# A change to a kernel

A Trainium2 kernel in raw Bass. Each change is traced through the code before it is run; then its result is given, and at the end why.

## The inputs

From the reference program:

~~~python
kernel_name = 'mk_seq_postln_d2_jaxref_r8_c25c16'
~~~

The reference program's inputs, by name, type and shape:

~~~text
L0_attn_x: float32 [8, 256, 128]
L0_attn_Wqkv: float32 [128, 384]
L0_attn_bqkv: float32 [384]
L0_attn_Wproj: float32 [128, 128]
L0_attn_bproj: float32 [128]
L0_ffn_W_exp: float32 [128, 512]
L0_ffn_b_exp: float32 [512]
L0_ffn_up_weights: float32 [9, 256, 2, 2]
L0_ffn_up_bias: float32 [512]
L0_ffn_down_weights: float32 [9, 256, 2, 2]
L0_ffn_W_con: float32 [512, 128]
L0_ffn_b_con: float32 [128]
L0_ffn_down_bias: float32 [128]
L1_attn_Wqa: float32 [128, 64]
L1_attn_Wqb: float32 [64, 128]
L1_attn_Wkva: float32 [128, 32]
L1_attn_Wkvb: float32 [32, 64]
L1_attn_Wout: float32 [128, 128]
L1_attn_bout: float32 [128]
L1_ffn_w_gate: int32 [384, 128]
L1_ffn_w_up: int32 [384, 128]
L1_ffn_w_down: int32 [128, 384]
~~~

## The kernel

This version passes the check below. Parts that the changes do not touch are left out, as marked.

~~~python
import numpy as np
import concourse.bass as bass
from concourse import mybir
from contextlib import ExitStack
NB = 8
T = 256
W = 128
P = 128
H = 16
D = W // H
TOK = NB * T
NT = TOK // P
QT = T // P
HU = 512
HC = HU // P
LOW = 7
HS = 384
SC = HS // P
DEQUANT = float(np.float32(1.0 / 127.0))
QLORA, KVLORA, KVH = 64, 32, 4
FT = 512
NF = TOK // FT
FS = FT // P
EPS = 1e-5
SCALE = float(D) ** -0.5
MASKED = -1e30
BATCHES = 2 * NB
HEADS = BATCHES * H
QUADS = HEADS // 4
STRIPS, GROUPS, STRIP = 4, 4, 32
ROWS, MAXROW = D, STRIP - 1
QK_RING, V_RING, E_RING, S_RING = 4, 3, 4, 3
VCOL, VPAD = 32, 264
FAC = 2 ** (LOW + 1) - 2
LEAD = 14
AT_QK, AT_QKIN, AT_ROPE = -42, -28, -34
AT_MT, AT_V, AT_PV = (-6, 2), 6, (12, 20)
AT_T, AT_ATT, AT_PROJ, AT_LN, AT_XT = 22, 24, 26, 28, 32
AT_UP1, AT_DN1, AT_LN1 = (34, 40, 44), 46, 50
AT_UP0, AT_GELU, AT_DN0, AT_LN0, AT_XT0 = (50, 56, 62, 66), 66, (72, 78), 80, 84
BXU, BXD, TURN, JOIN, BV, XB_AT, WF_AT, LATE = (4, 6), 16, 32, 22, 0, 14, 38, -2
FIRST, FINAL = AT_QK, HEADS + 40
STEPS = range(FIRST, FINAL, 2)
FIRST_AT, EARLY, FILL = (FIRST, FIRST, -14, -12), (None, -8, 0), 8
def batch_at(g, offset, layers=(0, 1)):
    b, rest = divmod(g - offset, H)
    return b if rest == 0 and 0 <= b < BATCHES and b // NB in layers else None
def projected_at(g):
    if g in EARLY:
        return EARLY.index(g)
    b = batch_at(g, AT_QK)
    return b if b is not None and b >= len(EARLY) else None
def loads_of(b):
    return b // QK_RING + (1 if b % QK_RING else 0)
def half_at(g, offsets):
    for t in range(2):
        if (b := batch_at(g, offsets[t])) is not None:
            return 2 * b + t
    return None
def tile_at(g, offset):
    n, rest = divmod(g - offset, 2 * H)
    return n if rest == 0 and 0 <= n < NF else None
def block_kernel(nc, x_nat, x_t, ones, wfirst, bfirst, wqk0, wv0, bqk0, bv0, wproj, bproj, u0, d0, fac_u, fac_d, bfw, bup, bcon, bdown,
                 wqa_t, wqb, wkva_t, wkvb, wout, bout, rope_c, rope_s, wi_all, ident, causal, out):
    F32, I32 = mybir.dt.float32, mybir.dt.int32
    ALU = mybir.AluOpType
    ACT = mybir.ActivationFunctionType
    AX = mybir.AxisListType
    ctx = ExitStack()
    with ctx:
        def sb(name, shape, dt=F32):
            return ctx.enter_context(nc.sbuf_tensor(name, shape, dt))
        def sem(name):
            return ctx.enter_context(nc.semaphore(name))
# ... lines 75 to 109 left out
        id32 = sb("id32", [P, P])
# ... lines 111 to 115 left out
        qk = sb("qk", [P, 2, 2, T])
        ry = sb("ry", [P, 2, T])
        rs = sb("rs", [P, 2, T])
        QK = sb("QK", [P, QK_RING, GROUPS, 2, T])
        V = sb("V", [P, V_RING, 4, VPAD])
        mx = sb("mx", [P, 2, QT, 8])
        mt = sb("mt", [8, 2, T])
        masked_s = sb("masked_s", [P, 2, T + P])
        E = sb("E", [P, E_RING, 4, 2 * T])
        O = sb("O", [P, 2, 2, T])
        rec = sb("rec", [P, 4 * QT * 2, 2])
        at = sb("at", [P, QT, W])
        att = sb("att", [P, T])
        NA, N0, N1 = [{"r": sb(f"r_{k}", [P, n, W]), "stats": sb(f"stats_{k}", [P, n, 6]), "mv": sb(f"mv_{k}", [P, n, 2]),
                       "ve": sb(f"ve_{k}", [P, n]), "nm": sb(f"nm_{k}", [P, n]), "rstd": sb(f"rstd_{k}", [P, n]),
                       "ln": sb(f"ln_{k}", [P, 2, n, W])}
                      for k, n in (("a", QT), ("f", FS), ("g", QT))]
        hid0 = sb("hid0", [P, HC, FT])
        hid1 = sb("hid1", [P, 2, SC, T])
        th = sb("th", [P, 2, T])
        gated = sb("gated", [P, 2, T])
        SM = [ctx.enter_context(nc.psum_tensor(f"SM{i}", [P, 512], F32)) for i in range(S_RING)]
        ST = [ctx.enter_context(nc.psum_tensor(f"ST{i}", [P, 512], F32)) for i in range(S_RING)]
        G = [ctx.enter_context(nc.psum_tensor(f"G{i}", [P, 512], F32)) for i in range(2)]
# ... lines 140 to 142 left out
        bv_ps, filled = sem("bv_ps"), sem("filled")
        idle_ready, first_ps, first_out = sem("idle_ready"), sem("first_ps"), sem("first_out")
        path_ready = [sem(f"path_ready{i}") for i in range(2)]
        mid_ready = sem("mid_ready")
        bx_ps, bx_out, bd_ps, bd_out = sem("bx_ps"), sem("bx_out"), sem("bd_ps"), sem("bd_out")
        up_ready, wup_ps, wup_ready, bhid_ready = sem("up_ready"), sem("wup_ps"), sem("wup_ready"), sem("bhid_ready")
        wl1_ps, wl1_ready, wf_ready = sem("wl1_ps"), sem("wl1_ready"), sem("wf_ready")
        pool_chain, dve_chain, act_chain = sem("pool_chain"), sem("dve_chain"), sem("act_chain")
        A = {n: sem(f"a_{n}") for n in (
            "qk_ps", "qk_out", "y_out", "rotated", "v_ps", "v_ready", "sm_ps", "max_done", "mt_ps", "mt_ready",
            "st_ps", "exp_done", "masked", "pv_ps", "t_ps", "at_ready", "att_ps", "att_ready", "proj_ps",
            "res_done", "var_ready", "ln_ready", "xt_ps", "xt_ready", "xb_ready")}
        F0 = {n: sem(f"f0_{n}") for n in (
            "up_ps", "pre_ready", "hid_ready", "down_ps", "res_done", "var_ready", "ln_ready", "xt_ps", "xt_ready", "xb_ready")}
        F1 = {n: sem(f"f1_{n}") for n in (
            "up_ps", "th_ready", "hid_ready", "down_ps", "res_done", "var_ready", "ln_ready")}
        A["o_ready"] = [sem(f"a_o_ready{t}") for t in range(2)]
        qk_in = [sem(f"qk_in{i}") for i in range(QK_RING)]
        ones_in = [sem(f"ones_in{i}") for i in range(QK_RING)]
        m_in = [sem(f"m_in{i}") for i in range(4)]
        swapped = [sem(f"swapped{i}") for i in range(2)]
        stored = [sem(f"stored{i}") for i in range(2)]
        g_bank = {}
        block = ctx.enter_context(nc.Block())
        def over_partitions(vec):
            return vec.rearrange("(a n) -> a n", a=1).broadcast_to([P, W])
        def layer(b):
            return b // NB
        def place(m):
            b, h = divmod(m, H)
            return b, h // STRIPS, h % STRIPS
        @block.sync
        def _(sp):
# ... lines 176 to 179 left out
            sp.dma_start(xt[:, T:TOK], x_t[:, T:TOK]).then_inc(ld["x"], 16)
            sp.dma_start(id32[:, :], ident).then_inc(ld["id"], 16)
            sp.dma_start(wv_sb[:, :], wv0).then_inc(ld["v"], 16)
            loads = [(ld["up"], facs[0][:, :, :], fac_u), (ld["up"], u_sb[:, :, :], u0),
# ... lines 184 to 199 left out
            for g in STEPS:
# ... lines 201 to 203 left out
                if b is not None:
# ... lines 205 to 210 left out
                    else:
                        sp.wait_ge(A["st_ps"], H * (b - QK_RING + 1))
                    for j in range(STRIPS):
                        sp.dma_start(QK[STRIP * j:STRIP * j + ROWS, b % QK_RING, :, :, :], qk[j:P:STRIPS, b % 2, :, :])\
# ... lines 215 to 229 left out
                if (b := batch_at(g - 2, AT_LN1, (1,))) is not None:
                    i = b - NB
                    sp.wait_ge(F1["ln_ready"], i + 1)
                    sp.dma_start(out[:, i * QT:(i + 1) * QT, :], N1["ln"][:, i % 2, :, :]).then_inc(stored[i % 2], 16)
            for i in range(2):
                sp.wait_ge(stored[i], 16 * NB // 2)
        @block.tensor
        def _(pe):
            claims = []
            def claim(task, semaphore, value):
                if len(claims) >= 2:
                    pe.wait_ge(*claims[-2])
                bank = G[len(claims) % 2]
                claims.append((semaphore, value))
                g_bank[task] = bank
                return bank
            def max_scores(m, c):
                b, r, j = place(m)
                if c == 1:
                    if b == 0 and j == 0:
                        pe.wait_ge(first_out, 2 * (r + 1))
                    elif m % H == 0:
                        pe.wait_ge(qk_in[b % QK_RING], 16 * STRIPS * loads_of(b))
                    if m >= S_RING:
                        pe.wait_ge(A["max_done"], m - S_RING + 1)
# ... lines 255 to 263 left out
            def exp_scores(m, c):
                b, r, j = place(m)
                if c == 0:
# ... lines 267 to 271 left out
                    if m >= S_RING:
                        pe.wait_ge(A["exp_done"], m - S_RING + 1)
                    else:
                        pe.wait_ge(filled, m + FILL - S_RING + 1)
# ... lines 276 to 279 left out
                if c == 1:
                    ins.then_inc(A["st_ps"], 1)
            def filler(m, c):
                j = m % STRIPS
                rows = slice(STRIP * j, STRIP * j + MAXROW)
                if c == 0 and m >= S_RING - FILL:
                    pe.wait_ge(filled, m + FILL - S_RING + 1)
                ins = nc.tensor.matmul(ST[m % S_RING][:, c * T:(c + 1) * T], QK[rows, 0, 0, 1, c * P:(c + 1) * P],
                                       QK[rows, 0, 0, 0, :], start=True, stop=True)
                if c == 1:
                    ins.then_inc(filled, 1)
            def scores(g):
                for long in range(2):
                    for m in (g + LEAD, g + LEAD + 1):
                        if 0 <= m < HEADS:
                            max_scores(m, 1 - long)
                    for m in (g, g + 1):
                        if 0 <= m < HEADS:
                            exp_scores(m, long)
                        elif -FILL <= m < 0:
                            filler(m, long)
# ... lines 301 to 303 left out
            for g in STEPS:
# ... lines 305 to 331 left out
                for r in range(GROUPS):
                    if g == FIRST_AT[r]:
# ... lines 334 to 341 left out
                        ins.then_inc(first_ps, 1)
                if (n := half_at(g, AT_MT)) is not None:
                    bank = claim(("mt", n), A["mt_ready"], n + 1)
                    if n == 0:
                        pe.wait_ge(ld["id"], 16)
                    pe.wait_ge(A["max_done"], 8 * (n + 1))
                    for q in range(QT):
                        ins = nc.tensor.transpose(bank[0:8, q * P:(q + 1) * P], mx[:, n % 2, q, :], id32[:, :])
                    ins.then_inc(A["mt_ps"], 1)
                if (b := batch_at(g, AT_T)) is not None:
                    bank = claim(("t", b), A["at_ready"], b + 1)
                    for t in range(2):
                        pe.wait_ge(A["o_ready"][t], b + 1)
                    for q in range(QT):
                        for t in range(2):
                            ins = nc.tensor.transpose(bank[:, (2 * q + t) * P:(2 * q + t + 1) * P],
                                                      O[:, b % 2, t, q * P:(q + 1) * P], id32[:, :])
                    ins.then_inc(A["t_ps"], 1)
                for c in range(HC):
                    if (n := tile_at(g, AT_UP0[c])) is not None:
                        bank = claim(("up0", n, c), F0["pre_ready"], HC * n + c + 1)
                        if c == 0:
                            pe.wait_ge(A["xt_ready"], 2 * (n + 1))
                            if n == 0:
                                pe.wait_ge(wup_ready, 1)
                        nc.tensor.matmul(bank[:, :], wup[:, c * P:(c + 1) * P], xt[:, n * FT:(n + 1) * FT],
                                         start=True, stop=True).then_inc(F0["up_ps"], 1)
                for c in range(SC):
# ... lines 370 to 380 left out
                for half_tile in range(2):
                    if (n := tile_at(g, AT_DN0[half_tile])) is not None:
# ... lines 383 to 392 left out
                        ins.then_inc(F0["down_ps"], 1)
                if (b := batch_at(g, AT_DN1, (1,))) is not None:
                    i = b - NB
                    bank = claim(("dn1", i), F1["res_done"], i + 1)
                    pe.wait_ge(F1["hid_ready"], SC * (i + 1))
                    for q in range(QT):
                        for c in range(SC):
                            ins = nc.tensor.matmul(bank[:, q * W:(q + 1) * W], hid1[:, i % 2, c, q * P:(q + 1) * P],
                                                   wf[:, 2, c * W:(c + 1) * W], start=(c == 0), stop=(c == SC - 1))
                    ins.then_inc(F1["down_ps"], 1)
                if (b := batch_at(g, AT_ATT)) is not None:
                    bank = claim(("att", b), A["att_ready"], b + 1)
                    pe.wait_ge(A["at_ready"], b + 1)
                    for q in range(QT):
                        ins = nc.tensor.transpose(bank[:, q * P:(q + 1) * P], at[:, q, :], id32[:, :])
                    ins.then_inc(A["att_ps"], 1)
                if (b := batch_at(g, AT_PROJ)) is not None:
                    bank = claim(("proj", b), A["res_done"], b + 1)
                    pe.wait_ge(A["att_ready"], b + 1)
                    if b == 0:
                        pe.wait_ge(ld["bv"], 32)
                    elif b == NB:
                        pe.wait_ge(ld["next"], 64)
                    for q in range(QT):
                        ins = nc.tensor.matmul(bank[:, q * P:(q + 1) * P], att[:, q * P:(q + 1) * P],
                                               (wproj_sb if layer(b) == 0 else wout_sb)[:, :], start=True, stop=True)
                    ins.then_inc(A["proj_ps"], 1)
                if (b := batch_at(g, AT_XT)) is not None:
                    bank = claim(("xt", b), A["xt_ready"], b + 1)
# ... lines 422 to 424 left out
                    ins.then_inc(A["xt_ps"], 1)
                if (n := tile_at(g, AT_XT0)) is not None:
                    bank = claim(("xt0", n), F0["xt_ready"], n + 1)
                    pe.wait_ge(F0["ln_ready"], n + 1)
                    for s in range(FS):
                        ins = nc.tensor.transpose(bank[:, s * P:(s + 1) * P], N0["ln"][:, n % 2, s, :], id32[:, :])
                    ins.then_inc(F0["xt_ps"], 1)
                if (n := half_at(g, AT_PV)) is not None:
                    b, t = divmod(n, 2)
                    bank = claim(("pv", n), A["o_ready"][t], b + 1)
                    if layer(b) == 0:
                        pe.wait_ge(A["exp_done"], 8 * (n + 1))
                    else:
                        pe.wait_ge(A["masked"], 4 * (n - 2 * NB + 1))
                    if t == 0:
                        pe.wait_ge(A["v_ready"], b + 1)
                    for e in range(2):
                        for k in range(QT):
                            q0 = k * P if layer(b) == 1 else 0
                            for j in range(STRIPS):
                                col = VPAD * 2 * k + 256 * e + VCOL * (STRIPS * t + j)
                                values = V[:, b % V_RING, :, :].rearrange("p x c -> p (x c)")[:, col:col + VCOL]
                                ins = nc.tensor.matmul(bank[VCOL * j:VCOL * (j + 1), q0:T], values,
                                                       E[:, (2 * n + e) % E_RING, j, k * T:(k + 1) * T - q0],
                                                       start=(e == 0 and k == 0), stop=(e == 1 and k == QT - 1))
                    ins.then_inc(A["pv_ps"], 1)
                if g == BV:
                    bank = claim("bv", bproj_ready, 1)
                    pe.wait_ge(bv_ready, 1)
                    pe.wait_ge(ld["bv"], 32)
                    nc.tensor.matmul(bank[:, 0:W], bv_all[:, :], wproj_sb[:, :], start=True, stop=True).then_inc(bv_ps, 1)
                if g == JOIN:
                    bank = claim("join", wl1_ready, 1)
                    pe.wait_ge(ld["l1"], 64)
                    nc.tensor.matmul(bank[:, 0:W], wqa_sb[:, :], wqb_sb[:, :], start=True, stop=True)
                    nc.tensor.matmul(bank[:, W:3 * W], wkva_sb[:, :], wkvb_sb[:, :], start=True, stop=True).then_inc(wl1_ps, 1)
                for i in range(2):
                    if g == BXU[i]:
# ... lines 463 to 483 left out
        def _(act):
# ... lines 485 to 488 left out
            for g in STEPS:
                for m in (g, g + 1):
                    if 0 <= m < HEADS:
                        a, j = divmod(m, 4)
                        b = m // H
                        act.wait_ge(A["st_ps"], m + 1)
                        if a >= E_RING:
                            act.wait_ge(A["pv_ps"], (a - E_RING) // 2 + 1)
                        n = 2 * T if layer(b) == 0 else T + P
                        act.activation(E[:, a % E_RING, j, 0:n], ST[m % S_RING][:, 0:n], ACT.Exp, scale=SCALE)\
                            .then_inc(A["exp_done"], 1)
                if (n := half_at(g, AT_MT)) is not None:
                    act.wait_ge(A["mt_ps"], n + 1)
                    if n >= 2:
                        act.wait_ge(m_in[(n - 2) % 4], 16 * ((n - 2) // 4 + 1))
                    act.activation(mt[:, n % 2, :], g_bank["mt", n][0:8, 0:T], ACT.Copy).then_inc(A["mt_ready"], 1)
                for c in range(SC):
                    if (b := batch_at(g, AT_UP1[c], (1,))) is not None:
                        i = SC * (b - NB) + c
                        act.wait_ge(F1["up_ps"], i + 1)
                        if i >= 2:
                            act.wait_ge(F1["hid_ready"], i - 1)
                        act.activation(th[:, i % 2, :], g_bank["up1", b - NB, c][:, 0:T], ACT.Tanh, scale=0.5)\
                            .then_inc(F1["th_ready"], 1)
                if (b := batch_at(g, AT_ATT)) is not None:
                    act.wait_ge(A["att_ps"], b + 1)
                    if b:
                        act.wait_ge(A["proj_ps"], b)
                    act.activation(att[:, :], g_bank["att", b][:, 0:T], ACT.Copy).then_inc(A["att_ready"], 1)
                if (b := batch_at(g, AT_XT)) is not None:
                    act.wait_ge(A["xt_ps"], b + 1)
                    x0 = (b % NB) * T
                    act.activation(xt[:, x0:x0 + T], g_bank["xt", b][:, 0:T], ACT.Copy).then_inc(A["xt_ready"], 1)
                if (n := tile_at(g, AT_XT0)) is not None:
                    act.wait_ge(F0["xt_ps"], n + 1)
                    act.activation(xt[:, n * FT:(n + 1) * FT], g_bank["xt0", n][:, :], ACT.Copy).then_inc(F0["xt_ready"], 1)
                for r in range(GROUPS):
                    if g == FIRST_AT[r]:
# ... lines 527 to 532 left out
                if (b := projected_at(g)) is not None:
                    act.wait_ge(A["qk_ps"], b)
                    if layer(b) == 0:
                        if b >= 3:
                            act.wait_ge(qk_in[(b - 2) % QK_RING], 16 * STRIPS * loads_of(b - 2))
                        elif b == 1:
                            act.wait_ge(ld["qk"], 32)
# ... lines 540 to 542 left out
                    else:
                        if b > NB:
                            act.wait_ge(A["rotated"], b - NB)
                        act.activation(ry[:, :, :], g_bank["qk", b][:, :].rearrange("p (s t) -> p s t", s=2), ACT.Copy)\
                            .then_inc(A["y_out"], 1)
                if (b := batch_at(g, AT_V)) is not None:
                    act.wait_ge(A["v_ps"], b + 1)
                    if b >= V_RING:
                        act.wait_ge(A["pv_ps"], 2 * (b - V_RING + 1))
                    elif b == 0:
                        act.wait_ge(v_clean, 3)
                    values = V[:, b % V_RING, :, 0:256].rearrange("p x (s c) -> p x s c", c=VCOL)[:, :, :, 0:D]
                    act.activation(values, g_bank["v", b][:, 0:T].rearrange("p (x s d) -> p x s d", x=4, d=D), ACT.Copy)\
                        .then_inc(A["v_ready"], 1)
                if (n := half_at(g, AT_PV)) is not None:
                    b, t = divmod(n, 2)
                    if t == 0:
                        act.wait_ge(A["pv_ps"], n + 1)
                        if b >= 2:
                            act.wait_ge(A["t_ps"], b - 1)
                        act.activation(O[:, b % 2, t, :], g_bank["pv", n][:, 0:T], ACT.Copy).then_inc(A["o_ready"][t], 1)
                if (n := tile_at(g, AT_GELU)) is not None:
                    act.wait_ge(F0["pre_ready"], HC * (n + 1))
                    act.activation(hid0[:, :, :], hid0[:, :, :], ACT.Gelu).then_inc(F0["hid_ready"], 1)
                if g == JOIN:
                    act.wait_ge(wl1_ps, 1)
                    act.activation(wl1[:, :, :], g_bank["join"][:, 0:3 * W].rearrange("p (s w) -> p s w", s=3), ACT.Copy)\
                        .then_inc(wl1_ready, 1)
                for i in range(2):
                    if g == BXU[i]:
                        act.wait_ge(bx_ps, i + 1)
                        act.activation(up[0][:, 2 * i:2 * i + 2, :],
                                       g_bank["bxu", i][:, 0:2 * (W + 1)].rearrange("p (c w) -> p c w", c=2), ACT.Copy).then_inc(bx_out, 1)
                if g == BXD:
                    act.wait_ge(bd_ps, 1)
                    act.activation(down[:, :, :], g_bank["bxd"][:, :].rearrange("p (c w) -> p c w", c=HC), ACT.Copy).then_inc(bd_out, 1)
                if g == TURN:
                    act.wait_ge(wup_ps, 1)
                    act.activation(wup[:, :], g_bank["turn"][:, :], ACT.Copy).then_inc(wup_ready, 1)
        @block.vector
        def _(dve):
            links = [0]
            def link(ins):
                links[0] += 1
                ins.then_inc(dve_chain, 1)
                dve.wait_ge(dve_chain, links[0])
            def statistics(N, first, n, var_ready):
                for s in range(first, first + n):
                    ins = nc.vector.bn_stats(N["stats"][:, s, :], N["r"][:, s, :])
                link(ins)
                for s in range(first, first + n):
                    ins = nc.vector.bn_aggr(N["mv"][:, s, :], N["stats"][:, s, :])
                ins.then_inc(var_ready, 1)
            nc.vector.memset(idle[:, :], 0.0).then_inc(idle_ready, 1)
            nc.vector.memset(V[:, :, :, :], 0.0).then_inc(v_clean, 1)
            dve.wait_ge(v_clean, 1)
            for e in range(2):
# ... lines 600 to 603 left out
            for g in STEPS:
                for m in (g + LEAD, g + LEAD + 1):
# ... lines 606 to 617 left out
                    else:
                        if m == NB * H:
                            dve.wait_ge(ld["rope"], 48)
                        if m >= NB * H + 2:
                            dve.wait_ge(A["max_done"], m - 1)
                        for q, lo, hi in ((1, 0, T), (0, T, T + P)):
                            ins = nc.vector.tensor_tensor_reduce(
                                out=masked_s[:, m % 2, lo:hi], in0=bank[:, lo:hi], in1=mask_sb[:, T + lo - hi:T], scale=-1.0,
                                scalar=3.0e38, op0=ALU.add, op1=ALU.min, accum_out=mx[:, n % 2, q, i:i + 1])
                    ins.then_inc(A["max_done"], 1)
                if (b := batch_at(g, AT_PV[1])) is not None:
                    dve.wait_ge(A["pv_ps"], 2 * (b + 1))
                    if b >= 2:
                        dve.wait_ge(A["t_ps"], b - 1)
                    nc.vector.tensor_copy(O[:, b % 2, 1, :], g_bank["pv", 2 * b + 1][:, 0:T]).then_inc(A["o_ready"][1], 1)
                if (b := batch_at(g, AT_T)) is not None:
                    dve.wait_ge(A["t_ps"], b + 1)
                    found = g_bank["t", b][:, :].rearrange("p (x c) -> p x c", c=VCOL)
                    link(nc.vector.reciprocal(rec[:, :, :], found[:, :, 2 * D:2 * D + 2]))
                    if b:
                        dve.wait_ge(A["att_ps"], b)
                    nc.vector.tensor_tensor(at[:, :, :].rearrange("p q (x e d) -> p (q x) e d", e=2, d=D),
                                            found[:, :, 0:2 * D].rearrange("p x (e d) -> p x e d", d=D),
                                            rec[:, :, :].unsqueeze(3).broadcast_to([P, 16, 2, D]), ALU.mult).then_inc(A["at_ready"], 1)
                for c in range(HC):
                    if (n := tile_at(g, AT_UP0[c])) is not None:
                        if n == 0 and c == 0:
                            dve.wait_ge(bhid_ready, 1)
                        if n and c == 0:
                            dve.wait_ge(F0["down_ps"], 2 * n)
                        dve.wait_ge(F0["up_ps"], HC * n + c + 1)
                        nc.vector.tensor_scalar(hid0[:, c, :], g_bank["up0", n, c][:, :], bhid[:, c:c + 1], None, ALU.add)\
                            .then_inc(F0["pre_ready"], 1)
                for c in range(SC):
# ... lines 652 to 675 left out
                if (b := batch_at(g, AT_DN1, (1,))) is not None:
# ... lines 677 to 681 left out
                    nc.vector.tensor_tensor(N1["r"][:, :, :], g_bank["dn1", i][:, 0:T].rearrange("p (q w) -> p q w", q=QT),
                                            xb[:, QT * i:QT * (i + 1), :], ALU.add).then_inc(F1["res_done"], 1)
                    dve.wait_ge(F1["res_done"], i + 1)
                    statistics(N1, 0, QT, F1["var_ready"])
                if (b := batch_at(g, AT_PROJ)) is not None:
                    dve.wait_ge(A["proj_ps"], b + 1)
                    if b == 0:
                        dve.wait_ge(xb0_ready, 1)
                    if layer(b) == 1 and b % 2 == 0:
                        dve.wait_ge(F0["xb_ready"], (b - NB) // 2 + 1)
                    if b:
                        dve.wait_ge(A["ln_ready"], b)
                    x0 = QT * (b % NB)
                    nc.vector.tensor_tensor(NA["r"][:, :, :], g_bank["proj", b][:, 0:T].rearrange("p (q w) -> p q w", q=QT),
                                            xb[:, x0:x0 + QT, :], ALU.add).then_inc(A["res_done"], 1)
                    dve.wait_ge(A["res_done"], b + 1)
                    statistics(NA, 0, QT, A["var_ready"])
                if g == BV - 2:
                    dve.wait_ge(ld["id"], 16)
                    dve.wait_ge(ld["bvc"], 16)
                    nc.vector.tensor_scalar(bv_all[:, :], id32[:, :], 0.0, bv_sb[:, 0:1], ALU.mult, ALU.add).then_inc(bv_ready, 1)
                if g == BV:
                    dve.wait_ge(bv_ps, 1)
                    nc.vector.tensor_tensor(bproj_sb[:, :], g_bank["bv"][:, 0:W], bproj_sb[:, :], ALU.add).then_inc(bproj_ready, 1)
        @block.gpsimd
        def _(pool):
            links = [0]
            def link(ins):
                links[0] += 1
                ins.then_inc(pool_chain, 1)
                pool.wait_ge(pool_chain, links[0])
            def normalise(N, n, parity, ln_ready):
                nc.gpsimd.tensor_scalar(N["nm"][:, :], N["mv"][:, :, 0], -1.0, 0.0, ALU.mult, ALU.add)
                link(nc.gpsimd.tensor_scalar(N["ve"][:, :], N["mv"][:, :, 1], 1.0, EPS, ALU.mult, ALU.add))
                link(nc.gpsimd.tensor_tensor(N["rstd"][:, :], N["ve"][:, :], half[:, 0:n], ALU.pow))
                for s in range(n):
                    ins = nc.gpsimd.tensor_scalar(N["ln"][:, parity, s, :], N["r"][:, s, :], N["nm"][:, s:s + 1],
                                                  N["rstd"][:, s:s + 1], ALU.add, ALU.mult)
                ins.then_inc(ln_ready, 1)
# ... lines 721 to 733 left out
            def mix(src, dst, c, stage, n, done):
                def weight(i, chunks=slice(0, HC)):
                    w = bfw_sb[:, c, stage, i, chunks].unsqueeze(2)
                    return w.broadcast_to([P, w.shape[1], n])
                nc.gpsimd.tensor_tensor(own[:, :, 0:n], src, weight(0), ALU.mult)
                pairs = (slice(0, HC, 2), slice(1, HC, 2)) if stage == 0 else (slice(0, 2), slice(2, HC))
                for here, there in (pairs, pairs[::-1]):
                    ins = nc.gpsimd.tensor_tensor(other[:, here, 0:n], src[:, there], weight(1, here), ALU.mult)
                link(ins)
                ins = nc.gpsimd.tensor_tensor(dst, own[:, :, 0:n], other[:, :, 0:n], ALU.add)
                ins.then_inc(done, 1)
            nc.gpsimd.memset(half[:, :], -0.5).then_inc(half_ready, 1)
            for i in range(1, QK_RING):
                nc.gpsimd.memset(QK[:, i, :, :, :], 0.0).then_inc(zeros_ready, 1)
            for g in STEPS:
                if NB * H <= g - 4 < HEADS and g % 4 == 0:
                    a = g // 4 - 1
                    pool.wait_ge(A["exp_done"], 4 * (a + 1))
                    for c in (0, T):
                        e = E[:, a % E_RING, :, c:c + P]
                        nc.gpsimd.affine_select(out=e, in_=e, pattern=[[0, 4], [1, P]], compare_op=ALU.is_ge,
                                                fill=0.0, base=0, channel_multiplier=-1).then_inc(A["masked"], 1)
                if (b := batch_at(g, AT_ROPE, (1,))) is not None:
                    if b == NB:
                        pool.wait_ge(ld["rope"], 48)
                    i = b - NB
                    pool.wait_ge(swapped[b % 2], 32 * (i // 2 + 1))
                    pool.wait_ge(qk_in[(b - 2) % QK_RING], 16 * STRIPS * loads_of(b - 2))
                    nc.gpsimd.tensor_tensor(ry[:, :, :], ry[:, :, :], ropec_sb[:, :, :], ALU.mult)
                    link(nc.gpsimd.tensor_tensor(rs[:, :, :], rs[:, :, :], ropes_sb[:, :, :], ALU.mult))
                    nc.gpsimd.tensor_tensor(qk[:, b % 2, :, :], ry[:, :, :], rs[:, :, :], ALU.add).then_inc(A["rotated"], 1)
                if (b := batch_at(g, AT_LN)) is not None:
                    if b == 0:
                        pool.wait_ge(half_ready, 1)
                    pool.wait_ge(A["var_ready"], b + 1)
                    if b >= 2:
                        pool.wait_ge(A["xt_ps"], b - 1)
                    normalise(NA, QT, b % 2, A["ln_ready"])
                    pool.wait_ge(A["ln_ready"], b + 1)
                    dst, src = xb[:, QT * (b % NB):QT * (b % NB + 1), :], NA["ln"][:, b % 2, :, :]
                    if layer(b) == 0:
                        if b == 0:
                            pool.wait_ge(bnext_ready, 1)
                        nc.gpsimd.tensor_tensor(dst, src, bcon_sb[:, :].unsqueeze(1).broadcast_to([P, QT, W]), ALU.add)\
                            .then_inc(A["xb_ready"], 1)
                    else:
                        nc.gpsimd.tensor_scalar(dst, src, 1.0, 0.0, ALU.mult, ALU.add).then_inc(A["xb_ready"], 1)
                if (n := tile_at(g, AT_LN0)) is not None:
                    pool.wait_ge(F0["var_ready"], 2 * (n + 1))
                    if n >= 2:
                        pool.wait_ge(F0["xt_ps"], n - 1)
                    normalise(N0, FS, n % 2, F0["ln_ready"])
                    pool.wait_ge(F0["ln_ready"], n + 1)
                    nc.gpsimd.tensor_tensor(xb[:, FS * n:FS * (n + 1), :], N0["ln"][:, n % 2, :, :],
                                            bout_sb[:, :].unsqueeze(1).broadcast_to([P, FS, W]), ALU.add).then_inc(F0["xb_ready"], 1)
                if (b := batch_at(g, AT_LN1, (1,))) is not None:
                    i = b - NB
                    pool.wait_ge(F1["var_ready"], i + 1)
                    if i >= 2:
                        pool.wait_ge(stored[i % 2], 16 * (i // 2))
                    normalise(N1, QT, i % 2, F1["ln_ready"])
                if g == BXU[0] - 2:
                    pool.wait_ge(ld["up"], 32)
                    paths(0)
                if g == XB_AT:
                    pool.wait_ge(ld["xb"], 16)
                    pool.wait_ge(bproj_ready, 1)
                    nc.gpsimd.tensor_tensor(xb[:, :, :], xb[:, :, :], bproj_sb[:, :].unsqueeze(1).broadcast_to([P, NT, W]), ALU.add)\
                        .then_inc(xb0_ready, 1)
                    pool.wait_ge(ld["next"], 64)
                    nc.gpsimd.tensor_tensor(bcon_sb[:, :], bcon_sb[:, :], bdown_sb[:, :], ALU.add).then_inc(bnext_ready, 1)
                if g == BXD - 4:
                    pool.wait_ge(ld["bf"], 64)
                    paths(1)
                    mix(d_sb[:, :, :], up[1][:, :, 0:W], 1, 1, W, mid_ready)
                    pool.wait_ge(mid_ready, 1)
                    mix(up[1][:, :, 0:W], d_sb[:, :, :], 1, 0, W, mid_ready)
                if g == BXD + 2:
                    pool.wait_ge(mid_ready, 2)
                    pool.wait_ge(bx_out, 2)
                    mix(up[0][:, :, :], up[1][:, :, :], 0, 0, W + 1, up_ready)
                    pool.wait_ge(up_ready, 1)
                    mix(up[1][:, :, :], up[0][:, :, :], 0, 1, W + 1, up_ready)
                    pool.wait_ge(up_ready, 2)
                    nc.gpsimd.tensor_tensor(bhid[:, :], up[0][:, :, W], bup_sb[:, :], ALU.add).then_inc(bhid_ready, 1)
                if g == WF_AT:
                    pool.wait_ge(ld["gate"], 16)
                    for j, scale in ((slice(0, 2), 1.0), (slice(2, 3), 0.5)):
                        nc.gpsimd.tensor_scalar(wf[:, j, :], wi[:, j, :], scale * DEQUANT, 0.0, ALU.mult, ALU.add)\
                            .then_inc(wf_ready, 1)
def _features():
    d, h = np.meshgrid(np.concatenate([np.arange(0, D, 2), np.arange(1, D, 2)]), np.arange(H), indexing="ij")
    return d.ravel(), h.ravel()
def _value_order():
    e, s, j, d = (x.ravel() for x in np.meshgrid(np.arange(2), np.arange(2), np.arange(STRIPS), np.arange(D), indexing="ij"))
    s2, j2, e2, d2 = (x.ravel() for x in np.meshgrid(np.arange(2), np.arange(STRIPS), np.arange(2), np.arange(D), indexing="ij"))
    return (8 * s + 4 * e + j, d), (8 * s2 + 4 * e2 + j2) * D + d2
def _constants():
    d, _ = _features()
    inv = (1.0 / np.float32(10000.0) ** (np.arange(0, D, 2, dtype=np.float32) / np.float32(D))).astype(np.float32)
    freqs = np.outer(np.arange(T, dtype=np.float32), inv).astype(np.float32)
    c = np.cos(freqs).astype(np.float32).T[d // 2]
    s = np.sin(freqs).astype(np.float32).T[d // 2] * np.where(d % 2 == 0, -1.0, 1.0).astype(np.float32)[:, None]
    i = np.arange(P)
    later = np.where(i[None, :] > i[:, None], np.float32(MASKED), np.float32(0.0))
    return {
        "ones": np.ones((STRIPS, GROUPS, T), np.float32),
        "rope_c": np.stack([c, c], 1), "rope_s": np.stack([s, s], 1),
        "ident": np.eye(P, dtype=np.float32), "causal": np.concatenate([np.zeros_like(later), later], 1).astype(np.float32),
    }
# ... lines 844 to 856 left out
def _pair_layout(up_weights, down_weights):
    f = np.arange(HU)
    out = np.empty((HU, 2, 2, 2), np.float32)
    for i in range(2):
        s = LOW + i
        k, j = (f >> (s + 1) << s) + f % (1 << s), f >> s & 1
        out[:, 0, i, 0], out[:, 0, i, 1] = up_weights[s, k, j, j], up_weights[s, k, j, 1 - j]
        out[:, 1, i, 0], out[:, 1, i, 1] = down_weights[s, k, j, j], down_weights[s, k, 1 - j, j]
    return out.reshape(HC, P, 2, 2, 2).transpose(1, 2, 3, 4, 0)
# ... lines 866 to 904 left out
_ORDER = ["x_nat", "x_t", "ones", "wfirst", "bfirst", "wqk0", "wv0", "bqk0", "bv0", "wproj", "bproj", "u0", "d0", "fac_u", "fac_d", "bfw", "bup", "bcon",
          "bdown", "wqa_t", "wqb", "wkva_t", "wkvb", "wout", "bout", "rope_c", "rope_s", "wi_all", "ident", "causal"]
def kernel(**inputs):
    import concourse.bacc as bacc
    from concourse.bass_utils import run_bass_kernel_spmd
    arrays = _arrays({k: np.asarray(v) for k, v in inputs.items()})
    arrays = {k: np.ascontiguousarray(arrays[k]) for k in _ORDER}
    nc = bacc.Bacc("TRN2", target_bir_lowering=False, num_devices=1)
    args = [nc.dram_tensor(k, v.shape, mybir.dt.from_np(v.dtype), kind="ExternalInput").ap() for k, v in arrays.items()]
    out = nc.dram_tensor("out", (P, NT, W), mybir.dt.float32, kind="ExternalOutput").ap()
    block_kernel(nc, *args, out)
    res = run_bass_kernel_spmd(nc, [arrays], core_ids=[0]).results[0]["out"]
    return res.transpose(1, 0, 2).reshape(NB, T, W)
~~~

## The check

Each version is built for the chip and then run in the instruction-level simulator with its race detector on. The run must end, and the outputs must be finite and agree with the reference within bounds. A version can fail by a data race, a semaphore race, a deadlock, NaN or inf, wrong values, a read of memory that it has not written, or a refusal by the build. The simulator fills memory that was never written with NaN and refuses most reads of bytes that still belong to an earlier tile.

## Change 1, to the kernel above

~~~diff
--- before.py
+++ after.py
@@ -30,16 +30,16 @@
 STRIPS, GROUPS, STRIP = 4, 4, 32
 ROWS, MAXROW = D, STRIP - 1
 QK_RING, V_RING, E_RING, S_RING = 4, 3, 4, 3
-VCOL, VPAD = 32, 264
+VCOL, VPAD, BLOCK = 32, 264, 32
 FAC = 2 ** (LOW + 1) - 2
 LEAD = 14
 AT_QK, AT_QKIN, AT_ROPE = -42, -28, -34
 AT_MT, AT_V, AT_PV = (-6, 2), 6, (12, 20)
-AT_T, AT_ATT, AT_PROJ, AT_LN, AT_XT = 22, 24, 26, 28, 32
-AT_UP1, AT_DN1, AT_LN1 = (34, 40, 44), 46, 50
+AT_NORM, AT_ATT, AT_PROJ, AT_LN, AT_XT = 22, 24, 26, 28, 32
+AT_UP1, AT_DN1, AT_LN1 = (34, 40, 44), 46, 56
 AT_UP0, AT_GELU, AT_DN0, AT_LN0, AT_XT0 = (50, 56, 62, 66), 66, (72, 78), 80, 84
 BXU, BXD, TURN, JOIN, BV, XB_AT, WF_AT, LATE = (4, 6), 16, 32, 22, 0, 14, 38, -2
-FIRST, FINAL = AT_QK, HEADS + 40
+FIRST, FINAL = AT_QK, HEADS + 44
 STEPS = range(FIRST, FINAL, 2)
 FIRST_AT, EARLY, FILL = (FIRST, FIRST, -14, -12), (None, -8, 0), 8
 def batch_at(g, offset, layers=(0, 1)):
@@ -122,9 +122,9 @@
         mt = sb("mt", [8, 2, T])
         masked_s = sb("masked_s", [P, 2, T + P])
         E = sb("E", [P, E_RING, 4, 2 * T])
-        O = sb("O", [P, 2, 2, T])
-        rec = sb("rec", [P, 4 * QT * 2, 2])
-        at = sb("at", [P, QT, W])
+        turned = sb("turned", [P, 2, T])
+        rec = sb("rec", [P, 2 * T // BLOCK, 2])
+        at = sb("at", [P, 2, T // BLOCK, 2 * D])
         att = sb("att", [P, T])
         NA, N0, N1 = [{"r": sb(f"r_{k}", [P, n, W]), "stats": sb(f"stats_{k}", [P, n, 6]), "mv": sb(f"mv_{k}", [P, n, 2]),
                        "ve": sb(f"ve_{k}", [P, n]), "nm": sb(f"nm_{k}", [P, n]), "rstd": sb(f"rstd_{k}", [P, n]),
@@ -150,13 +150,12 @@
         pool_chain, dve_chain, act_chain = sem("pool_chain"), sem("dve_chain"), sem("act_chain")
         A = {n: sem(f"a_{n}") for n in (
             "qk_ps", "qk_out", "y_out", "rotated", "v_ps", "v_ready", "sm_ps", "max_done", "mt_ps", "mt_ready",
-            "st_ps", "exp_done", "masked", "pv_ps", "t_ps", "at_ready", "att_ps", "att_ready", "proj_ps",
+            "st_ps", "exp_done", "masked", "pv_ps", "turned", "rec_ready", "at_ready", "att_ready", "proj_ps",
             "res_done", "var_ready", "ln_ready", "xt_ps", "xt_ready", "xb_ready")}
         F0 = {n: sem(f"f0_{n}") for n in (
             "up_ps", "pre_ready", "hid_ready", "down_ps", "res_done", "var_ready", "ln_ready", "xt_ps", "xt_ready", "xb_ready")}
         F1 = {n: sem(f"f1_{n}") for n in (
             "up_ps", "th_ready", "hid_ready", "down_ps", "res_done", "var_ready", "ln_ready")}
-        A["o_ready"] = [sem(f"a_o_ready{t}") for t in range(2)]
         qk_in = [sem(f"qk_in{i}") for i in range(QK_RING)]
         ones_in = [sem(f"ones_in{i}") for i in range(QK_RING)]
         m_in = [sem(f"m_in{i}") for i in range(4)]
@@ -348,15 +347,6 @@
                     for q in range(QT):
                         ins = nc.tensor.transpose(bank[0:8, q * P:(q + 1) * P], mx[:, n % 2, q, :], id32[:, :])
                     ins.then_inc(A["mt_ps"], 1)
-                if (b := batch_at(g, AT_T)) is not None:
-                    bank = claim(("t", b), A["at_ready"], b + 1)
-                    for t in range(2):
-                        pe.wait_ge(A["o_ready"][t], b + 1)
-                    for q in range(QT):
-                        for t in range(2):
-                            ins = nc.tensor.transpose(bank[:, (2 * q + t) * P:(2 * q + t + 1) * P],
-                                                      O[:, b % 2, t, q * P:(q + 1) * P], id32[:, :])
-                    ins.then_inc(A["t_ps"], 1)
                 for c in range(HC):
                     if (n := tile_at(g, AT_UP0[c])) is not None:
                         bank = claim(("up0", n, c), F0["pre_ready"], HC * n + c + 1)
@@ -400,12 +390,6 @@
                             ins = nc.tensor.matmul(bank[:, q * W:(q + 1) * W], hid1[:, i % 2, c, q * P:(q + 1) * P],
                                                    wf[:, 2, c * W:(c + 1) * W], start=(c == 0), stop=(c == SC - 1))
                     ins.then_inc(F1["down_ps"], 1)
-                if (b := batch_at(g, AT_ATT)) is not None:
-                    bank = claim(("att", b), A["att_ready"], b + 1)
-                    pe.wait_ge(A["at_ready"], b + 1)
-                    for q in range(QT):
-                        ins = nc.tensor.transpose(bank[:, q * P:(q + 1) * P], at[:, q, :], id32[:, :])
-                    ins.then_inc(A["att_ps"], 1)
                 if (b := batch_at(g, AT_PROJ)) is not None:
                     bank = claim(("proj", b), A["res_done"], b + 1)
                     pe.wait_ge(A["att_ready"], b + 1)
@@ -431,7 +415,7 @@
                     ins.then_inc(F0["xt_ps"], 1)
                 if (n := half_at(g, AT_PV)) is not None:
                     b, t = divmod(n, 2)
-                    bank = claim(("pv", n), A["o_ready"][t], b + 1)
+                    bank = claim(("pv", n), A["turned"], n + 1)
                     if layer(b) == 0:
                         pe.wait_ge(A["exp_done"], 8 * (n + 1))
                     else:
@@ -510,11 +494,6 @@
                             act.wait_ge(F1["hid_ready"], i - 1)
                         act.activation(th[:, i % 2, :], g_bank["up1", b - NB, c][:, 0:T], ACT.Tanh, scale=0.5)\
                             .then_inc(F1["th_ready"], 1)
-                if (b := batch_at(g, AT_ATT)) is not None:
-                    act.wait_ge(A["att_ps"], b + 1)
-                    if b:
-                        act.wait_ge(A["proj_ps"], b)
-                    act.activation(att[:, :], g_bank["att", b][:, 0:T], ACT.Copy).then_inc(A["att_ready"], 1)
                 if (b := batch_at(g, AT_XT)) is not None:
                     act.wait_ge(A["xt_ps"], b + 1)
                     x0 = (b % NB) * T
@@ -554,13 +533,6 @@
                     values = V[:, b % V_RING, :, 0:256].rearrange("p x (s c) -> p x s c", c=VCOL)[:, :, :, 0:D]
                     act.activation(values, g_bank["v", b][:, 0:T].rearrange("p (x s d) -> p x s d", x=4, d=D), ACT.Copy)\
                         .then_inc(A["v_ready"], 1)
-                if (n := half_at(g, AT_PV)) is not None:
-                    b, t = divmod(n, 2)
-                    if t == 0:
-                        act.wait_ge(A["pv_ps"], n + 1)
-                        if b >= 2:
-                            act.wait_ge(A["t_ps"], b - 1)
-                        act.activation(O[:, b % 2, t, :], g_bank["pv", n][:, 0:T], ACT.Copy).then_inc(A["o_ready"][t], 1)
                 if (n := tile_at(g, AT_GELU)) is not None:
                     act.wait_ge(F0["pre_ready"], HC * (n + 1))
                     act.activation(hid0[:, :, :], hid0[:, :, :], ACT.Gelu).then_inc(F0["hid_ready"], 1)
@@ -625,20 +597,18 @@
                                 out=masked_s[:, m % 2, lo:hi], in0=bank[:, lo:hi], in1=mask_sb[:, T + lo - hi:T], scale=-1.0,
                                 scalar=3.0e38, op0=ALU.add, op1=ALU.min, accum_out=mx[:, n % 2, q, i:i + 1])
                     ins.then_inc(A["max_done"], 1)
-                if (b := batch_at(g, AT_PV[1])) is not None:
-                    dve.wait_ge(A["pv_ps"], 2 * (b + 1))
-                    if b >= 2:
-                        dve.wait_ge(A["t_ps"], b - 1)
-                    nc.vector.tensor_copy(O[:, b % 2, 1, :], g_bank["pv", 2 * b + 1][:, 0:T]).then_inc(A["o_ready"][1], 1)
-                if (b := batch_at(g, AT_T)) is not None:
-                    dve.wait_ge(A["t_ps"], b + 1)
-                    found = g_bank["t", b][:, :].rearrange("p (x c) -> p x c", c=VCOL)
-                    link(nc.vector.reciprocal(rec[:, :, :], found[:, :, 2 * D:2 * D + 2]))
+                if (b := batch_at(g, AT_NORM)) is not None:
+                    dve.wait_ge(A["turned"], 2 * (b + 1))
                     if b:
-                        dve.wait_ge(A["att_ps"], b)
-                    nc.vector.tensor_tensor(at[:, :, :].rearrange("p q (x e d) -> p (q x) e d", e=2, d=D),
-                                            found[:, :, 0:2 * D].rearrange("p x (e d) -> p x e d", d=D),
-                                            rec[:, :, :].unsqueeze(3).broadcast_to([P, 16, 2, D]), ALU.mult).then_inc(A["at_ready"], 1)
+                        dve.wait_ge(A["at_ready"], b)
+                    found = turned[:, :, :].rearrange("p t (x c) -> p (t x) c", c=BLOCK)
+                    nc.vector.reciprocal(rec[:, :, :], found[:, :, 2 * D:2 * D + 2]).then_inc(A["rec_ready"], 1)
+                if (b := batch_at(g, AT_ATT)) is not None:
+                    dve.wait_ge(A["at_ready"], b + 1)
+                    if b:
+                        dve.wait_ge(A["proj_ps"], b)
+                    nc.vector.transpose(att[:, :].rearrange("p (x t c) -> p x t c", t=2, c=2 * D), at[:, :, :, :].rearrange("p t x c -> p x t c"))\
+                        .then_inc(A["att_ready"], 1)
                 for c in range(HC):
                     if (n := tile_at(g, AT_UP0[c])) is not None:
                         if n == 0 and c == 0:
@@ -696,6 +666,12 @@
                                             xb[:, x0:x0 + QT, :], ALU.add).then_inc(A["res_done"], 1)
                     dve.wait_ge(A["res_done"], b + 1)
                     statistics(NA, 0, QT, A["var_ready"])
+                if (n := half_at(g, AT_PV)) is not None:
+                    b, t = divmod(n, 2)
+                    dve.wait_ge(A["pv_ps"], n + 1)
+                    if b:
+                        dve.wait_ge(A["at_ready"], b)
+                    nc.vector.transpose(turned[:, t, :], g_bank["pv", n][:, 0:T]).then_inc(A["turned"], 1)
                 if g == BV - 2:
                     dve.wait_ge(ld["id"], 16)
                     dve.wait_ge(ld["bvc"], 16)
@@ -753,6 +729,15 @@
                         e = E[:, a % E_RING, :, c:c + P]
                         nc.gpsimd.affine_select(out=e, in_=e, pattern=[[0, 4], [1, P]], compare_op=ALU.is_ge,
                                                 fill=0.0, base=0, channel_multiplier=-1).then_inc(A["masked"], 1)
+                if (b := batch_at(g, AT_NORM)) is not None:
+                    pool.wait_ge(A["rec_ready"], b + 1)
+                    if b:
+                        pool.wait_ge(A["att_ready"], b)
+                    found = turned[:, :, :].rearrange("p t (x c) -> p (t x) c", c=BLOCK)
+                    nc.gpsimd.tensor_tensor(at[:, :, :, :].rearrange("p t x (e d) -> p (t x) e d", d=D),
+                                            found[:, :, 0:2 * D].rearrange("p x (e d) -> p x e d", d=D),
+                                            rec[:, :, :].unsqueeze(3).broadcast_to([P, 2 * T // BLOCK, 2, D]), ALU.mult)\
+                        .then_inc(A["at_ready"], 1)
                 if (b := batch_at(g, AT_ROPE, (1,))) is not None:
                     if b == NB:
                         pool.wait_ge(ld["rope"], 48)
@@ -826,7 +811,7 @@
     return d.ravel(), h.ravel()
 def _value_order():
     e, s, j, d = (x.ravel() for x in np.meshgrid(np.arange(2), np.arange(2), np.arange(STRIPS), np.arange(D), indexing="ij"))
-    s2, j2, e2, d2 = (x.ravel() for x in np.meshgrid(np.arange(2), np.arange(STRIPS), np.arange(2), np.arange(D), indexing="ij"))
+    j2, s2, e2, d2 = (x.ravel() for x in np.meshgrid(np.arange(STRIPS), np.arange(2), np.arange(2), np.arange(D), indexing="ij"))
     return (8 * s + 4 * e + j, d), (8 * s2 + 4 * e2 + j2) * D + d2
 def _constants():
     d, _ = _features()
~~~

### Trace

1. The diff in order.
 - Constants: BLOCK=32 added, AT_T becomes AT_NORM (22), AT_LN1 50→56, FINAL HEADS+40→HEADS+44.
 - Buffers: O [P,2,2,256] goes, `turned` [P,2,256] comes, `rec` becomes [P,16,2], `at` becomes [P,2,8,16].
 - Semaphores: t_ps, att_ps and both o_ready go; turned and rec_ready come.
 - PE: the "t" and "att" transposes and their bank claims go; pv is released by `turned`.
 - ACT: the att copy and the O copy of half 0 go.
 - DVE: the O copy, PSUM reciprocal and multiply go. A reciprocal from `turned`, a transpose into `att` and a transpose out of the pv bank come.
 - Pool: a multiply into `at` comes.
 - Host: `_value_order` swaps the loops s2 and j2.

2. Layout out of PV. Output rows 32j..32j+31 hold the 32 V columns of strip j: e=0 values 0..7, e=1 values 8..15, denominators 16 and 17. The 256 columns are tokens. `nc.vector.transpose(turned[:, t, :], bank[:, 0:T])` works on 32×32 blocks, as the Trainium skill's VectorE page states of the DVE transpose, each within its own 32 partitions. So turned[32j+i, t, 32x+c] = row 32j+c, token 32x+i. Is every input row written? `bank[VCOL*j:VCOL*(j+1), q0:T]` with start on k=0, where q0=0, covers 32 rows × 256 columns for each j, and V is zeroed whole. Every element read is written.

3. Normalisation shapes. `found` is "p t (x c) -> p (t x) c": 2·8=16 blocks of 32. found[:, :, 16:18] is [P,16,2], equal to rec. Pool output "p t x (e d) -> p (t x) e d" is [P,16,2,8]; in0 and the broadcast rec are the same. Operands are all SBUF, so Pool touches no PSUM. Denominator e multiplies values e, as before. Layer 1 masks only later keys, so each token keeps its diagonal term and the denominator is not zero.

4. Second transpose. Input `at` as "p x t c": strides x 16, t 128, c 1; 32 consecutive elements are (t,c) of one x. Output att column 32x+... is contiguous. So att[32j+16t+8e+d, 32x+i] = at[32j+i, t, x, 8e+d]. Features run j,t,e,d and columns are tokens, in order. The proj matmul reads att[:, q*128:...] as lhsT, which needs feature partitions and token columns. The order j2,s2,e2,d2 with head 8·s2+4·e2+j2 matches; the old order t,j,e,d matched the old line in the same way. The application to wproj, bv0 and wout is in `_arrays`, left out.
 Both sides have 256 elements per partition and three free dims, the last of size 16. The Trainium skill does not say whether the transpose takes a block spread over two dims, nor names fp32 explicitly. Nothing printed refuses it, but it stays a risk.

5. Is `turned` overwritten early? For b=1, t=0, g=28: DVE waits at_ready≥1, incremented by Pool at g=22 after its read of b=0. The reciprocal's read of b=0 finished before rec_ready=1, which Pool waited on. For b=15 the wait is at_ready≥15, from g=246; the transpose is at g=252. For b=0 nothing precedes. Closed by `dve.wait_ge(A["at_ready"], b)`.

6. Reads of new data. Reciprocal b waits turned≥2(b+1): both halves, also needed on the same engine since the drain does not make a read after write safe. Pool waits rec_ready≥b+1, which follows that wait, so both rec and turned are ordered. DVE's att transpose waits at_ready≥b+1; PE proj waits att_ready≥b+1. All closed.

7. Overwrites. `rec` b: DVE waits at_ready≥b, so Pool has read b-1. `at` b: Pool waits att_ready≥b, so DVE has read b-1. `att` b: DVE waits proj_ps≥b, so PE has read b-1. Single-slot buffers, all three closed.

8. PSUM claims. pv claim n is released at turned≥n+1; the DVE transposes run in n order (steps 12, 20, 28, ..., 260), values 1..32. Removing two claims per batch changes parity, but `claim` recomputes bank and wait from the list. Readers use g_bank under the same task. No remaining printed line uses g_bank "t" or "att".

9. Could DVE's late place for the pv transpose form a cycle? pv steps are g≡4 mod 8. One-off claims after pv in program order are at 0, 4, 6, 16, 22 and 32 in the printed constants; the first pv is at 12, so none shares its step. The second claim after pv waits for turned, in a later step. DVE at step 12 first needs maxima and any UP1 result, whose PE work uses claims before pv. ACT and DVE waits there name the same or earlier steps. The exact place of `scores(g)` is left out; no same-step claim depends on turned.

10. Pool cycle. At g=22 Pool waits rec_ready 1, from DVE at the same step before any wait on Pool's new work. At g=24 DVE waits at_ready 1, from Pool at 22. Pool before that runs the mixes at 12 and 18 and XB at 14, which wait on ACT steps ≤16, loads and DVE step 0. A middle trip b=8: rec at 150, at at 150, att at 152, proj at 154. Pool's LN for b-1 at 140 waits var_ready from DVE step 138. Last: 262, 264, 266. No backward wait.

11. Moving LN1 to 56. i=0: DN1 at 174, LN1 at 184, store at 186; next DN1 at 190. The N1 overwrite guard is in left out lines, but a wait on the LN1 of 184 is met before 190. Pool i=2 at 216 waits stored[0]≥16, issued at 186. Last b=15: LN1 at 296, store at 298. STEPS ends at 298 because FINAL is 300. Final waits of 64 per stored: four stores each, met.

12. Waits removed with the old blocks. PE loses at_ready and o_ready; its claims, att_ready, exp_done/masked and v_ready guard its operands. The id32 load is still waited for at mt n=0, before later transposes. ACT loses att_ps, t_ps and proj_ps; its V writes wait pv_ps, E writes wait pv_ps, xt writes wait xt_ps, and matmuls complete in order. DVE loses t_ps and pv_ps 2(b+1), replaced by pv_ps≥n+1. The mx guard is partly left out.

13. Weighing. No order or value fault follows from printed lines. The riskiest new access is the overwrite of single-buffered `turned` while Pool may read it; `dve.wait_ge(A["at_ready"], b)` closes it. The remaining doubt is the split-block transpose operand and the unseen host arrays. The forecast is a pass.

Verdict before the run: it passes the check (chance of passing: 80 in 100).

### Result

The version passed the check.

## Why change 1 passed

A near version deadlocked:

~~~text
DeadlockException: Deadlock detected!
simulate(): machine quiescent with 5 timeline(s) still parked — deadlock:
  Core 0: SP is stuck at I-6274 (UnconditionalBranch, just after kernel.py:232): stored1 (Sem203) is 48 and must be >= 64. Everything found on this core that adds to it has run; SP I-283 (DMACopy, kernel.py:232) is the last in program order.
  Core 0: PE is stuck at I-6282 (EventSemaphore, just after kernel.py:390): barrier_Pool_Activation_PE_DVE_SP_release (Sem97) is 0 and must be >= 1. PL I-6289 (EventSemaphore) would add 4, but comes 1 instruction after I-6288, where PL is stuck.
[cut]
~~~

From that version to this one:

~~~diff
--- before.py
+++ after.py
@@ -40,5 +40,5 @@
 AT_UP0, AT_GELU, AT_DN0, AT_LN0, AT_XT0 = (50, 56, 62, 66), 66, (72, 78), 80, 84
 BXU, BXD, TURN, JOIN, BV, XB_AT, WF_AT, LATE = (4, 6), 16, 32, 22, 0, 14, 38, -2
-FIRST, FINAL = AT_QK, HEADS + 40
+FIRST, FINAL = AT_QK, HEADS + 44
 STEPS = range(FIRST, FINAL, 2)
 FIRST_AT, EARLY, FILL = (FIRST, FIRST, -14, -12), (None, -8, 0), 8
@@ -598,10 +598,4 @@
                                 scalar=3.0e38, op0=ALU.add, op1=ALU.min, accum_out=mx[:, n % 2, q, i:i + 1])
                     ins.then_inc(A["max_done"], 1)
-                if (n := half_at(g, AT_PV)) is not None:
-                    b, t = divmod(n, 2)
-                    dve.wait_ge(A["pv_ps"], n + 1)
-                    if b:
-                        dve.wait_ge(A["at_ready"], b)
-                    nc.vector.transpose(turned[:, t, :], g_bank["pv", n][:, 0:T]).then_inc(A["turned"], 1)
                 if (b := batch_at(g, AT_NORM)) is not None:
                     dve.wait_ge(A["turned"], 2 * (b + 1))
@@ -673,4 +667,10 @@
                     dve.wait_ge(A["res_done"], b + 1)
                     statistics(NA, 0, QT, A["var_ready"])
+                if (n := half_at(g, AT_PV)) is not None:
+                    b, t = divmod(n, 2)
+                    dve.wait_ge(A["pv_ps"], n + 1)
+                    if b:
+                        dve.wait_ge(A["at_ready"], b)
+                    nc.vector.transpose(turned[:, t, :], g_bank["pv", n][:, 0:T]).then_inc(A["turned"], 1)
                 if g == BV - 2:
                     dve.wait_ge(ld["id"], 16)
~~~

The easiest place to break was the loop bound. `AT_LN1` moves from 50 to 56, and with `HEADS` = 256 the last batch, b = 15, reaches LN1 at 240 + 56 = 296. Its store, placed by `batch_at(g - 2, AT_LN1, (1,))`, falls at 298. `FIRST, FINAL = AT_QK, HEADS + 44` gives 300, so `STEPS` ends at 298 and holds both.

The near version kept `HEADS + 40`, so its last step was 294. LN1 and the store for i = 7 were never emitted. Buffer 1 then received only i = 1, 3 and 5, which is 3 × 16 = 48, while `sp.wait_ge(stored[i], 16 * NB // 2)` asks for 64. The message says exactly that: stored1 is 48, must be >= 64, and everything that adds to it has run. PE stands at the barrier as a consequence. `stored[0]` was complete, because its last store is at 282.

The rule comes from the code: every offset step of the last batch must lie below `FINAL`. With the old offset 50 the steps were 290 and 292, which `HEADS + 40` covered.

The single-buffered data path also holds: `turned` and `rec` are protected by at_ready, `at` by att_ready, and `att` by proj_ps.

The trace in hindsight. The forecast was right. Step 11 decided it: LN1 at 296, store at 298, four stores for each buffer. Step 1 says that `rec` becomes [P,16,2], but the old `4 * QT * 2` is also 16, so its shape did not change. Step 12 gives incomplete lists. "ACT loses att_ps, t_ps and proj_ps" omits the removed wait `act.wait_ge(A["pv_ps"], n + 1)`, and "DVE loses t_ps and pv_ps 2(b+1)" omits `dve.wait_ge(A["att_ps"], b)`. Neither omission hides a fault, since the ACT copy and the DVE multiply they guarded are gone, DVE's new transpose has its own pv_ps wait, and Pool's new multiply waits for att_ready before it overwrites `at`. The pass settles step 4's doubts for this check: the builder and simulator accept the split-block fp32 transpose, and the host arrays follow the new order. Steps 4, 9, 11 and 12 rested partly on left-out lines. Behaviour on a chip was not run.

To carry over. When a stage offset in a statically unrolled pipeline grows, compute the last batch's step for that stage and for its trailing store, compare both with the loop's last step, and count the increments that the final waits need.
